# A change to a kernel

A Trainium2 kernel in Tile. Each change is traced through the code before it is run; then its result is given, and at the end why.

## The kernel

This version passes the check below.

~~~python
from contextlib import ExitStack
import numpy as np
import concourse.bass as bass
import concourse.tile as tile
from concourse import mybir
from concourse._compat import with_exitstack
F32 = mybir.dt.float32
U8 = mybir.dt.uint8
AF = mybir.ActivationFunctionType
ALU = mybir.AluOpType
AX = mybir.AxisListType
PSUM = bass.MemoryType.PSUM
P = 128
NT, FT = 8, 16
DI, DS, DC = 32, 16, 4
NQ = 4
NJ = DI * DS // P
DJ = DI // NJ
NG = 4
CG = P // NG
WIN = 8
ROWS = 4
NS = ROWS * P
BAND = 8
GN_EPS = 1e-5
BN_EPS = 1e-5
LN_MIN = 2.0**-6
def _constants(H):
    parts = {}
    neg = np.zeros((NJ, NQ, DJ, NQ, P), np.float32)
    red = np.zeros((P, NQ, NQ, DJ), np.float32)
    gsum = np.zeros((2, NQ, DS, 2, NJ, NQ, DJ), np.float32)
    for q in range(NQ):
        for e in range(DJ):
            neg[:, q, e, q, _state(e)] = -1.0
            red[_state(e), q, q, e] = 1.0
        for g in range(2):
            gsum[g, q, :, g, :, q, :] = 1.0
    parts["neg"] = neg.reshape(P, -1)
    parts["red"] = red.reshape(P, -1)
    parts["gsum"] = gsum.reshape(P, -1)
    parts["group"] = np.kron(np.eye(NG), np.full((CG, CG), 1.0 / CG)).astype(np.float32)
    parts["ident"] = np.eye(P, dtype=np.float32)
    parts["neghalf"] = np.full((P, CG), -0.5, np.float32)
    return _packed(parts)
def _state(e):
    return np.arange(DS) + P - DS if e == DJ - 1 else np.arange(DS) * (DJ - 1) + e
def _bilinear(n):
    m = n // WIN
    at = np.arange(n, dtype=np.float32) * np.float32((m - 1) / (n - 1))
    i0 = np.clip(np.floor(at).astype(np.int32), 0, m - 2)
    return i0, (at - i0.astype(np.float32)).astype(np.float32)
def _segments(n):
    i0, _ = _bilinear(n)
    return [(k, int(np.argmax(i0 == k)), int(np.argmax(i0 == k) + (i0 == k).sum())) for k in range(n // WIN - 1)]
def _upsampling(H):
    iy, fy = _bilinear(H)
    ix, fx = _bilinear(P)
    wx = np.zeros((P // WIN, P), np.float32)
    wx[ix, np.arange(P)] = 1.0 - fx
    wx[ix + 1, np.arange(P)] += fx
    up = np.zeros((2, 4, P // WIN, H // WIN, ROWS, P), np.float32)
    for h in range(H):
        y0, r = divmod(h, WIN)
        for y, f in ((iy[h], 1.0 - fy[h]), (iy[h] + 1, fy[h])):
            if f != 0:
                up[r // ROWS, y - y0 + 1, :, y0, r % ROWS] = f * wx
    return up.reshape(P, -1)
def _packed(parts):
    cols, at = {}, 0
    for name, a in parts.items():
        cols[name] = (at, at + a.shape[1])
        at += a.shape[1]
    return np.ascontiguousarray(np.concatenate(list(parts.values()), axis=1)), cols
def _mamba_layout(w):
    f32 = np.float32
    win, wcv, wx = w["in_proj_w"], w["conv1d_w"], w["x_proj_w"]
    def half(a):
        a = a.reshape(*a.shape[:-2], 2, NQ, NJ, DJ)
        return np.ascontiguousarray(np.swapaxes(a, -3, -2)).reshape(*a.shape[:-4], 2 * P)
    pin = np.zeros((P, NT, DI), f32)
    pcv = np.zeros((P, NT, DI), f32)
    pz = np.zeros((P, NT, DI), f32)
    for t in range(NT):
        pz[t * FT : (t + 1) * FT, t, :] = win[DI:, :].T
        for k in range(DC):
            s = t - (DC - 1) + k
            if s >= 0:
                pin[s * FT : (s + 1) * FT, t, :] = win[:DI, :].T
                pcv[s * FT : (s + 1) * FT, t, :] = wcv[:, 0, k][None, :]
    pdt1 = np.zeros((NJ, NQ, DJ, NJ, NQ, DJ), f32)
    pdt2 = np.zeros((NJ, NQ, DJ, NJ, NQ, DJ), f32)
    pb = np.zeros((NJ, NQ, DJ, NQ, DS), f32)
    pc = np.zeros((NJ, NQ, DJ, NQ, DS), f32)
    alog = np.zeros((NJ, NQ, DJ, NQ, P), f32)
    po = np.zeros((P, NT, DI), f32)
    by_d = wx.reshape(-1, NJ, DJ)
    for q in range(NQ):
        pdt1[:, q, :, :, q, :] = by_d[0][:, :, None, None]
        pdt2[:, q, :, :, q, :] = w["dt_proj_w"][:, 0].reshape(NJ, DJ)[None, None, :, :]
        pb[:, q, :, q, :] = by_d[1 : 1 + DS].transpose(1, 2, 0)
        pc[:, q, :, q, :] = by_d[1 + DS :].transpose(1, 2, 0)
        for e in range(DJ):
            alog[:, q, e, q, _state(e)] = w["A_log"].reshape(NJ, DJ, DS)[:, e, :]
    for t in range(NT):
        po[t * FT : (t + 1) * FT, t, :] = w["out_proj_w"]
    one = np.ones((NT, 1), f32)
    fold, fcols = _packed({"in": half(pin), "cv": half(pcv), "dt1": pdt1.reshape(P, P), "dt2": pdt2.reshape(P, P)})
    keep, kcols = _packed(
        {
            "z": half(pz),
            "xb": pb.reshape(P, -1),
            "xcm": pc.reshape(P, -1),
            "d": half(one * w["D"][None, :])[:P, None],
            "out": half(po).reshape(P, 2, P).transpose(2, 1, 0).reshape(P, -1),
            "conv_b": w["conv_b"][:, None],
            "conv1d_b": half(one * w["conv1d_b"][None, :])[:P, None],
            "dt_b": half(one * w["dt_proj_b"][None, :])[:P, None],
            "gn_w": w["gn_w"][:, None],
            "gn_b": w["gn_b"][:, None],
        }
    )
    return (
        {"conv": _conv_layout(w["conv_w"]), "fold": fold, "alog": alog.reshape(P, -1), "keep": keep},
        {"fold": fcols, "keep": kcols},
    )
def _conv_layout(w):
    return np.ascontiguousarray(w.transpose(1, 2, 3, 0).reshape(P, 9 * P))
def _load_band(nc, pool, src, r0, rows, H):
    xb = pool.tile([P, rows + 2, P + 2], F32, tag="band", name="band")
    lo, hi = max(r0 - 1, 0), min(r0 + rows + 1, H)
    nc.gpsimd.memset(xb[:, :, 0 : P + 2 : P + 1], 0.0)
    if lo == r0:
        nc.gpsimd.memset(xb[:, 0, :], 0.0)
    if hi == r0 + rows:
        nc.gpsimd.memset(xb[:, rows + 1, :], 0.0)
    nc.sync.dma_start(out=xb[:, lo - r0 + 1 : hi - r0 + 1, 1 : P + 1], in_=src[:, lo:hi, :])
    return xb
def _rstd(nc, pool, var, eps, tag):
    v = pool.tile([P, 1], F32, tag=tag + "v", name="rstd_v")
    r = pool.tile([P, 1], F32, tag=tag + "r", name="rstd_r")
    t = pool.tile([P, 1], F32, tag=tag + "t", name="rstd_t")
    nc.vector.tensor_scalar_add(v, var, eps)
    nc.scalar.activation(t, v, AF.Sqrt)
    nc.vector.reciprocal(r, t)
    nc.vector.tensor_tensor(t, r, r, ALU.mult)
    nc.vector.tensor_tensor(t, t, v, ALU.mult)
    nc.vector.tensor_scalar(t, t, -0.5, 1.5, ALU.mult, ALU.add)
    nc.vector.tensor_tensor(r, r, t, ALU.mult)
    return r
def _affine(nc, pool, mean, rstd, gamma, beta, tag):
    s = pool.tile([P, 1], F32, tag=tag + "s", name="aff_s")
    t = pool.tile([P, 1], F32, tag=tag + "b", name="aff_t")
    nc.vector.tensor_tensor(s, rstd, gamma, ALU.mult)
    nc.vector.tensor_tensor(t, mean, s, ALU.mult)
    nc.vector.tensor_tensor(t, beta, t, ALU.subtract)
    return s, t
def _layer_weights(nc, pool, dram, cols, con):
    kc = cols["keep"]
    conv = pool.tile([P, 9, P], F32, tag="conv", name="conv")
    nc.sync.dma_start(out=conv.rearrange("p a b -> p (a b)"), in_=dram["conv"])
    fold = pool.tile([P, cols["fold"]["dt2"][1]], F32, tag="fold", name="fold")
    nc.sync.dma_start(out=fold, in_=dram["fold"])
    keep = pool.tile([P, kc["gn_b"][1]], F32, tag="keep", name="keep")
    nc.sync.dma_start(out=keep, in_=dram["keep"])
    rep = pool.tile([P, NQ, P], F32, tag="rep", name="rep")
    nc.sync.dma_start(out=rep.rearrange("p a b -> p (a b)"), in_=dram["alog"])
    def f(name):
        a, b = cols["fold"][name]
        return fold[:, a:b]
    def k(name):
        a, b = kc[name]
        return keep[:, a:b]
    w_in = pool.tile([P, 2, P], F32, tag="w_in", name="w_in")
    nc.vector.tensor_tensor(w_in.rearrange("p a b -> p (a b)"), f("in"), f("cv"), ALU.mult)
    w_dt = pool.tile([P, P], F32, tag="w_dt", name="w_dt")
    nc.vector.tensor_tensor(w_dt, f("dt1"), f("dt2"), ALU.mult)
    flat = rep.rearrange("p a b -> p (a b)")
    nc.scalar.activation(flat, flat, AF.Exp)
    nc.vector.tensor_tensor(flat, flat, con["neg"], ALU.mult)
    return {
        "conv": conv,
        "in": w_in,
        "z": k("z").rearrange("p (a b) -> p a b", a=2),
        "dt": w_dt,
        "rep": rep,
        "xb": k("xb"),
        "xcm": k("xcm"),
        "d": k("d"),
        "out": k("out").rearrange("p (a b) -> p a b", a=2),
        "conv_b": k("conv_b"),
        "conv1d_b": k("conv1d_b"),
        "dt_b": k("dt_b"),
        "gn_w": k("gn_w"),
        "gn_b": k("gn_b"),
    }
SPAN = NT - 1
BAND_AT = -22.0
CONV_AT = (-12.75, -12.7, -11.6, -11.5, -11.35, -11.25, -11.2, -11.05, -10.85)
TURN_AT = -10.5
IN_AT = (-10.0, -9.75, -9.65, -9.05)
SILU_AT = -8.52
BC_AT = (-8.25, -7.45)
DT_AT = (-7.85, -6.7)
SOFTPLUS_AT = -5.62
PROD_AT = -6.85
OWN_AT = (-6.3, -5.8)
U_AT, OWN_U_AT = -5.0, -4.3
STORE_AT = -4.15
LOAD_AT, INJECT_AT = -3.7, -1.8
REP_AT = -1.2
SUM_AT = 0.35
D_AT = (1.25, 4.2)
V_AT = (3.79, 7.39)
OUT_AT, STATS_AT, KEEP_AT = 7.9, 12.5, 13.85
def _mamba(tc, src, w, con, dst, scratch, stats, H):
    nc = tc.nc
    ctx = ExitStack()
    bandp = ctx.enter_context(tc.tile_pool(name="bandp", bufs=2))
    seq = ctx.enter_context(tc.tile_pool(name="seq", bufs=2))
    tmp = ctx.enter_context(tc.tile_pool(name="tmp", bufs=2))
    st = ctx.enter_context(tc.tile_pool(name="st", bufs=1))
    ps_set = ctx.enter_context(tc.tile_pool(name="ps_set", bufs=3, space=PSUM))
    ps_y = ctx.enter_context(tc.tile_pool(name="ps_y", bufs=1, space=PSUM))
    ps_one = ctx.enter_context(tc.tile_pool(name="ps_one", bufs=1, space=PSUM))
    red = con["red"].rearrange("p (q d) -> p q d", q=NQ)
    gsum = con["gsum"].rearrange("p (g d) -> p g d", g=2)
    ntile = H // ROWS
    live = {}
    bands = {}
    def one():
        return ps_one.tile([P, NS], F32, tag="one", name="one")
    def band(k):
        b, r0 = divmod(k * ROWS, H)
        bands[k * ROWS // BAND] = _load_band(nc, bandp, src[b], r0, BAND, H)
    def conv(k, tap):
        if tap == 0:
            live[k] = {"py": one(), "band": bands[k * ROWS // BAND]}
        xb, py = live[k]["band"], live[k]["py"]
        r = (k * ROWS) % BAND
        kh, kw = divmod(tap, 3)
        nc.tensor.matmul(
            py.rearrange("p (r w) -> p r w", r=ROWS),
            lhsT=w["conv"][:, tap, :],
            rhs=xb[:, r + kh : r + kh + ROWS, kw : kw + P],
            start=(tap == 0),
            stop=(tap == 8),
        )
        if tap == 8:
            yc = live[k]["yc"] = tmp.tile([P, NS], F32, tag="yc", name="yc")
            nc.scalar.activation(yc, py, AF.Identity, bias=w["conv_b"])
    def turn(k):
        s = live[k]
        p = one()
        for r in range(ROWS):
            nc.tensor.transpose(p[:, r * P : (r + 1) * P], s["yc"][:, r * P : (r + 1) * P], con["ident"])
        s["y"] = tmp.tile([P, NS], F32, tag="y", name="y")
        nc.scalar.copy(s["y"], p)
    def project(k, i, g):
        s = live[k]
        if (i, g) == (0, 0):
            s["xc"] = seq.tile([P, 2, NS], F32, tag="xc", name="xc")
            s["zs"] = seq.tile([P, 2, NS], F32, tag="zs", name="zs", bufs=3)
        p = one()
        nc.tensor.matmul(p, lhsT=w[("in", "z")[i]][:, g, :], rhs=s["y"], start=True, stop=True)
        if i == 0:
            nc.scalar.activation(s["xc"][:, g, :], p, AF.Identity, bias=w["conv1d_b"])
        else:
            nc.scalar.copy(s["zs"][:, g, :], p)
    def silu(k):
        for name in ("xc", "zs"):
            nc.scalar.activation(live[k][name], live[k][name], AF.Silu)
    def step(k, g):
        s = live[k]
        if g == 0:
            s["dt"] = seq.tile([P, 2, NS], F32, tag="dt", name="dt")
        p = one()
        nc.tensor.matmul(p, lhsT=w["dt"], rhs=s["xc"][:, g, :], start=True, stop=True)
        nc.scalar.activation(s["dt"][:, g, :], p, AF.Identity, bias=w["dt_b"])
    def softplus(k):
        nc.scalar.activation(live[k]["dt"], live[k]["dt"], AF.Softplus)
    def scaled(k):
        s = live[k]
        u = s["u"] = seq.tile([P, 2, NS], F32, tag="u", name="u")
        nc.gpsimd.tensor_tensor(u, s["dt"], s["xc"], ALU.mult)
    def store(k):
        s = live[k]
        su = s["su"] = scratch.tile([NT, DJ, NJ, NS], F32, tag="su", name="su")
        for g in range(2):
            for j in range(NJ):
                nc.sync.dma_start(
                    out=su[g * NQ : (g + 1) * NQ, :, j, :].rearrange("q e s -> (q e) s"),
                    in_=s["u"][j * NQ * DJ : (j + 1) * NQ * DJ, g, :],
                )
        sb = s["sb"] = scratch.tile([NT - 1, DS, 2, NS], F32, tag="sb", name="sb")
        for i, at in enumerate((0, DS)):
            nc.sync.dma_start(
                out=sb[:, :, i].rearrange("t n s -> (t n) s"), in_=s["bc"][at : at + P - DS, i, :]
            )
    def inout(k, i):
        s = live[k]
        if i == 0:
            s["bc"] = tmp.tile([P, 2, NS], F32, tag="bc", name="bc")
        p = one()
        for g in range(2):
            nc.tensor.matmul(
                p[g * NQ * DS : (g + 1) * NQ * DS, :],
                lhsT=w[("xb", "xcm")[i]],
                rhs=s["xc"][:, g, :],
                start=True,
                stop=True,
            )
        nc.scalar.copy(s["bc"][:, i, :], p)
    def product(k):
        s = live[k]
        s["prod"] = tmp.tile([P, NS], F32, tag="prod", name="prod")
        nc.gpsimd.tensor_tensor(s["prod"], s["bc"][:, 0, :], s["bc"][:, 1, :], ALU.mult)
    def own(k, g):
        s = live[k]
        if g == 0:
            s["t1"] = seq.tile([P, 2, NS], F32, tag="t1", name="t1")
        p = one()
        nc.tensor.matmul(p, lhsT=gsum[:, g, :], rhs=s["prod"], start=True, stop=True)
        nc.scalar.copy(s["t1"][:, g, :], p)
    def own_u(k):
        s = live[k]
        nc.gpsimd.tensor_tensor(s["t1"], s["t1"], s["u"], ALU.mult)
        nc.scalar.activation(s["xc"], s["xc"], AF.Copy, scale=w["d"])
        nc.gpsimd.tensor_tensor(s["t1"], s["t1"], s["xc"], ALU.add)
    def load(k, t):
        s = live[k]
        n = P - DS
        ur = s["ur", t] = st.tile([P, NJ, NS], F32, tag="ur", name="ur", bufs=3)
        u = s["su"][t]
        nc.sync.dma_start(out=ur[:n], in_=u[: DJ - 1].unsqueeze(0).to_broadcast([DS, DJ - 1, NJ, NS]))
        nc.sync.dma_start(out=ur[n:], in_=u[DJ - 1].unsqueeze(0).to_broadcast([DS, NJ, NS]))
        m = s["bc", t] = st.tile([P, 2, NS], F32, tag="bcr", name="bcr", bufs=5)
        b = s["sb"][t]
        nc.sync.dma_start(out=m[:n], in_=b.unsqueeze(1).to_broadcast([DS, DJ - 1, 2, NS]))
        nc.sync.dma_start(out=m[n:], in_=b)
    def inject(k, t):
        s = live[k]
        b = s["h", t] = st.tile([P, NJ, NS], F32, tag="h", name="h", bufs=4)
        nc.gpsimd.tensor_tensor(b, s["ur", t], s["bc", t][:, 0].unsqueeze(1).to_broadcast([P, NJ, NS]), ALU.mult)
    def decay(k, t):
        s = live[k]
        g, q = divmod(t, NQ)
        a = s["a", t] = [ps_set.tile([P, 2, NS], F32, tag="set", name="set") for _ in range(2)]
        for j in range(NJ):
            r = slice(j * NQ * DJ, (j + 1) * NQ * DJ)
            nc.tensor.matmul(
                a[j // 2][:, j % 2, :],
                lhsT=w["rep"][r, q, :],
                rhs=s["dt"][r, g, :],
                start=True,
                stop=True,
                tile_position=(r.start, 0),
            )
        for x in a:
            nc.scalar.activation(x, x, AF.Exp)
    def token(k, t, jp):
        s = live[k]
        if jp == 0:
            s["r", t] = st.tile([P, NJ, NS], F32, tag="r", name="r", bufs=2)
        pt = s["a", t][jp]
        js = slice(2 * jp, 2 * jp + 2)
        nc.vector.tensor_tensor(pt, pt, s["h", t - 1][:, js, :], ALU.mult)
        nc.vector.tensor_tensor(
            s["r", t][:, js, :], pt, s["bc", t - 1][:, 1].unsqueeze(1).to_broadcast([P, 2, NS]), ALU.mult
        )
        if t < NT - 1:
            nc.vector.tensor_tensor(s["h", t][:, js, :], pt, s["h", t][:, js, :], ALU.add)
    def through(k, g):
        s = live[k]
        s["ys", g] = ps_y.tile([P, NS], F32, tag="ys", name="ys")
        nc.tensor.matmul(s["ys", g], lhsT=con["ident"], rhs=s["t1"][:, g, :], start=True, stop=False)
    def gather(k, t):
        s = live[k]
        g, q = divmod(t, NQ)
        r = s.pop(("r", t))
        for j in range(NJ):
            a = j * NQ * DJ
            nc.tensor.matmul(
                s["ys", g][a : a + NQ * DJ, :],
                lhsT=red[:, q, :],
                rhs=r[:, j, :],
                start=False,
                stop=(q == NQ - 1),
                tile_position=(0, a),
            )
    def gate(k, g):
        s = live[k]
        v = s["v", g] = seq.tile([P, NS], F32, tag=f"v{g}", name="v")
        nc.vector.tensor_tensor(v, s["ys", g], s["zs"][:, g, :], ALU.mult)
    def out(k):
        s = live[k]
        po = ps_y.tile([P, NS], F32, tag="ys", name="po")
        for r in range(ROWS):
            for g in range(2):
                nc.tensor.matmul(
                    po[:, r * P : (r + 1) * P],
                    lhsT=s["v", g][:, r * P : (r + 1) * P],
                    rhs=w["out"][:, g, :],
                    start=(g == 0),
                    stop=(g == 1),
                )
        o = s["o"] = tmp.tile([P, NS], F32, tag="o", name="o")
        nc.scalar.copy(o, po)
    def spread(k):
        nc.vector.bn_stats(stats[:, k // ntile, k % ntile, :], live[k]["o"])
    def keep(k):
        b, r0 = divmod(k * ROWS, H)
        nc.sync.dma_start(
            out=dst[b][:, r0 : r0 + ROWS, :].rearrange("p r w -> p (r w)"), in_=live.pop(k)["o"]
        )
    todo = []
    def put(k, at, f, *args):
        todo.append((k * SPAN + at, len(todo), f, (k, *args)))
    for k in range(len(src) * ntile):
        if k * ROWS % BAND == 0:
            put(k, BAND_AT, band)
        for tap in range(9):
            put(k, CONV_AT[tap], conv, tap)
        put(k, TURN_AT, turn)
        for n in range(4):
            put(k, IN_AT[n], project, *divmod(n, 2))
        put(k, SILU_AT, silu)
        for i in range(2):
            put(k, BC_AT[i], inout, i)
        for g in range(2):
            put(k, DT_AT[g], step, g)
        put(k, SOFTPLUS_AT, softplus)
        put(k, PROD_AT, product)
        put(k, U_AT, scaled)
        for g in range(2):
            put(k, OWN_AT[g], own, g)
        put(k, OWN_U_AT, own_u)
        put(k, STORE_AT, store)
        for t in range(NT - 1):
            put(k, LOAD_AT + t, load, t)
            put(k, INJECT_AT + t, inject, t)
        for t in range(1, NT):
            put(k, REP_AT + t, decay, t)
            for jp in range(2):
                put(k, t - 1 + jp / 2, token, t, jp)
            put(k, SUM_AT + t, gather, t)
        for g in range(2):
            put(k, D_AT[g], through, g)
            put(k, V_AT[g], gate, g)
        put(k, OUT_AT, out)
        put(k, STATS_AT, spread)
        put(k, KEEP_AT, keep)
    E = mybir.EngineType
    with tc.manual_schedule(engines={E.PE, E.Activation, E.DVE, E.Pool, E.SP}):
        for _, _, f, args in sorted(todo, key=lambda x: x[:2]):
            f(*args)
    ctx.close()
def _norm(nc, sp, pp, w, con, stats, b):
    mv = sp.tile([P, 2], F32, tag=f"mv{b}", name="mv")
    nc.vector.bn_aggr(mv, stats[:, b].rearrange("p a b -> p (a b)"))
    pm = pp.tile([P, 1], F32, tag="one", name="pm")
    nc.tensor.matmul(pm, lhsT=con["group"], rhs=mv[:, 0:1], start=True, stop=True)
    mean = sp.tile([P, 1], F32, tag=f"mean{b}", name="mean")
    nc.vector.tensor_copy(mean, pm)
    dev = sp.tile([P, 1], F32, tag=f"dev{b}", name="dev")
    nc.vector.tensor_tensor(dev, mv[:, 0:1], mean, ALU.subtract)
    nc.vector.tensor_tensor(dev, dev, dev, ALU.mult)
    nc.vector.tensor_tensor(dev, dev, mv[:, 1:2], ALU.add)
    pv = pp.tile([P, 1], F32, tag="one", name="pv")
    nc.tensor.matmul(pv, lhsT=con["group"], rhs=dev, start=True, stop=True)
    rstd = _rstd(nc, sp, pv, GN_EPS, f"gn{b}")
    return _affine(nc, sp, mean, rstd, w["gn_w"], w["gn_b"], f"gn{b}")
def _gates(tc, src, w, con, y, stats, wm, b1, up, dst, H):
    nc = tc.nc
    B = len(src)
    nh, nw = H // WIN, P // WIN
    npair = nw // 2
    with tc.tile_pool(name="dg", bufs=2) as dp, tc.tile_pool(name="dg1", bufs=1) as sp, tc.tile_pool(
        name="ps_t", bufs=2, space=PSUM
    ) as pst, tc.tile_pool(name="ps_g", bufs=1, space=PSUM) as psg:
        norm = [_norm(nc, sp, psg, w, con, stats, b) for b in range(B)]
        weights = sp.tile([P, nh, ROWS * P], F32, tag="up", name="up")
        nc.sync.dma_start(out=weights.rearrange("p y n -> p (y n)"), in_=up)
        hidden = []
        for b in range(B):
            h = sp.tile([CG, nh + 3, nw], F32, tag=f"hid{b}", name="hid")
            nc.gpsimd.memset(h, 0.0)
            hidden.append(h)
        order = [(b, y0) for b in range(B) for y0 in range(nh)]
        live = {at: {} for at in order}
        def by_row(a, windows=True):
            if windows:
                return a.rearrange("p x r w -> p r x w")
            return a.rearrange("p r (x w) -> p r x w", x=nw)
        def load(b, y0):
            s = live[b, y0]
            rows = slice(y0 * WIN, (y0 + 1) * WIN)
            s["g"] = dp.tile([P, WIN, P], F32, tag="g", name="g", bufs=4)
            nc.sync.dma_start(out=s["g"], in_=y[b][:, rows, :])
            s["xr"] = dp.tile([P, WIN, P], F32, tag="xr", name="xr", bufs=4)
            nc.sync.dma_start(out=s["xr"], in_=src[b][:, rows, :])
        def residual(b, y0):
            s = live[b, y0]
            g, xr = s.pop("g"), s.pop("xr")
            nc.scalar.activation(g, g, AF.Silu, bias=norm[b][1], scale=norm[b][0])
            s["x"] = dp.tile([P, nw, WIN, WIN], F32, tag="x1", name="x1", bufs=14)
            nc.gpsimd.tensor_tensor(by_row(s["x"]), by_row(xr, False), by_row(g, False), ALU.add)
        def turn(b, y0):
            s = live[b, y0]
            x = s["x"].rearrange("p x r w -> p (x r w)")
            pt = pst.tile([P, npair, P], F32, tag="pt", name="pt")
            for k in range(npair):
                nc.tensor.transpose(pt[:, k, :], x[:, k * P : (k + 1) * P], con["ident"])
            s["xt"] = dp.tile([P, npair, P], F32, tag="xt", name="xt")
            nc.vector.tensor_copy(s["xt"], pt)
            s["xq"] = dp.tile([P, npair, P], F32, tag="xq", name="xq")
            nc.scalar.activation(s["xq"], pt, AF.Square)
            sq = dp.tile([P, nw, WIN * WIN], F32, tag="sq", name="sq")
            nc.scalar.activation(sq.rearrange("p x r -> p (x r)"), x, AF.Square)
            s["nsq"] = dp.tile([P, nw], F32, tag="nsq", name="nsq")
            nc.vector.tensor_reduce(s["nsq"], sq, AX.X, ALU.add)
            nc.vector.tensor_scalar_mul(s["nsq"], s["nsq"], -0.5)
        def density(b, y0):
            s = live[b, y0]
            xt, xq, nsq = s.pop("xt"), s.pop("xq"), s.pop("nsq")
            pg = psg.tile([P, 2, 512], F32, tag="pg", name="pg")
            tiles = [(a, a * P // 2, g * CG) for g in range(NG) for a in range(2)]
            for a, pa, c0 in tiles:
                nc.tensor.matmul(
                    pg[c0 : c0 + CG, a, : npair * CG],
                    lhsT=con["neghalf"][pa : pa + P // 2, :],
                    rhs=xq[pa : pa + P // 2, :, c0 : c0 + CG],
                    start=True,
                    stop=False,
                )
            for k in range(npair):
                for a, pa, c0 in tiles:
                    xg = xt[pa : pa + P // 2, k, c0 : c0 + CG]
                    nc.tensor.matmul(
                        pg[c0 : c0 + CG, a, k * CG : (k + 1) * CG],
                        lhsT=xg,
                        rhs=xg,
                        start=False,
                        stop=(k == npair - 1),
                    )
            kk = s["kk"] = dp.tile([P, 2, npair, CG], F32, tag="kk", name="kk", bufs=3)
            nc.vector.tensor_tensor(
                kk,
                pg[:, :, : npair * CG].rearrange("p a (k d) -> p a k d", k=npair),
                nsq.rearrange("p (k a) -> p a k", a=2).unsqueeze(3).to_broadcast([P, 2, npair, CG]),
                ALU.add,
            )
            nc.gpsimd.tensor_scalar_min(kk, kk, 0.0)
            nc.scalar.activation(kk, kk, AF.Exp)
        def total(b, y0):
            s = live[b, y0]
            s["den"] = dp.tile([P, 2, npair], F32, tag="den", name="den")
            nc.vector.tensor_reduce(s["den"], s.pop("kk"), AX.X, ALU.add)
        def hide(b, y0):
            p = psg.tile([CG, nw], F32, tag="one", name="ph")
            nc.tensor.matmul(
                p, lhsT=wm["w1"], rhs=live[b, y0].pop("den").rearrange("p a k -> p k a"), start=True, stop=True
            )
            nc.scalar.activation(hidden[b][:, y0 + 1, :], p, AF.Relu, bias=b1, scale=1.0 / CG)
        def gate(b, y0):
            s = live[b, y0]
            p = psg.tile([P, P], F32, tag="one", name="pz")
            h = hidden[b][:, y0 : y0 + 4, :].rearrange("p y x -> p (y x)")
            for a in range(0, P, P // 2):
                nc.tensor.matmul(p[a : a + P // 2, :], lhsT=h, rhs=wm["w2"], start=True, stop=False)
                nc.tensor.matmul(p[a : a + P // 2, :], lhsT=wm["one"], rhs=wm["b2"], start=False, stop=True)
            s["e"] = dp.tile([P, P], F32, tag="e", name="e")
            nc.scalar.activation(s["e"], p, AF.Exp, scale=-1.0)
        def gain(b, y0):
            e = live[b, y0]["e"]
            nc.vector.tensor_scalar_add(e, e, 1.0)
            nc.vector.reciprocal(e, e)
            nc.vector.tensor_scalar_add(e, e, 0.5)
        def spread(b, y0):
            s = live[b, y0]
            pu = s["pu"] = pst.tile([P, 2 * ROWS, P], F32, tag="pt", name="pu")
            for n in range(2):
                q = slice(n * P // 2, (n + 1) * P // 2)
                nc.tensor.matmul(
                    pu[:, n * ROWS : (n + 1) * ROWS, :].rearrange("p r w -> p (r w)"),
                    lhsT=s["e"][q, :],
                    rhs=weights[q, y0, :],
                    start=True,
                    stop=True,
                )
        def apply(b, y0):
            s = live[b, y0]
            o = s["o"] = dp.tile([P, WIN, P], F32, tag="o", name="o")
            nc.vector.tensor_tensor(by_row(o, False), by_row(s["pu"], False), by_row(s["x"]), ALU.mult)
        def keep(b, y0):
            nc.sync.dma_start(out=dst[b][:, y0 * WIN : (y0 + 1) * WIN, :], in_=live.pop((b, y0))["o"])
        N = len(order)
        stages = ((0, turn), (1, density), (2, total), (3, hide), (5, gate), (6, gain), (6, spread), (7, apply), (7, keep))
        E = mybir.EngineType
        with tc.manual_schedule(engines={E.PE, E.Activation, E.DVE, E.Pool, E.SP}):
            for n in range(-6, N + 8):
                if n % 2 == 0:
                    for m in range(max(n + 4, 0), min(n + 6, N)):
                        load(*order[m])
                    for m in range(max(n + 2, 0), min(n + 4, N)):
                        residual(*order[m])
                for lag, stage in stages:
                    if 0 <= n - lag < N:
                        stage(*order[n - lag])
def _basic_block(tc, src, y, norm, x3, w1, w2, bn, out, B, H):
    nc = tc.nc
    pairs = BAND // 2
    with tc.tile_pool(name="bb", bufs=1) as cp, tc.tile_pool(name="bband", bufs=2) as bp, tc.tile_pool(
        name="ps_c", bufs=2, space=PSUM
    ) as pp:
        def combined():
            return bp.tile([P, 4, pairs, P + 2], F32, tag="comb", name="comb")
        bnc = cp.tile([P, 4], F32, tag="bnc", name="bnc")
        nc.sync.dma_start(out=bnc, in_=bn)
        ws = []
        for n, wd in enumerate((w1, w2)):
            room = [combined().rearrange("p a b c -> p (a b c)")[:, : 9 * P] for _ in range(2)]
            wt, sg = room
            nc.sync.dma_start(out=wt, in_=wd)
            nc.scalar.activation(sg, wt, AF.Sign)
            nc.vector.tensor_tensor(sg, sg, wt, ALU.subtract)
            nc.vector.tensor_tensor(wt, wt, sg, ALU.add)
            u = cp.tile([P, 4, 3, P], F32, tag=f"u{n}", name=f"u{n}")
            g = wt.rearrange("p (k t c) -> p k t c", k=3, t=3)
            half = sg.rearrange("p (k t c) -> p k t c", k=3, t=3)
            nc.vector.tensor_copy(u[:, 0:4:3], g[:, 0:3:2])
            nc.vector.tensor_tensor(half[:, 0], g[:, 0], g[:, 2], ALU.add)
            nc.vector.tensor_tensor(u[:, 1], half[:, 0], g[:, 1], ALU.add)
            nc.vector.tensor_tensor(u[:, 2], half[:, 0], g[:, 1], ALU.subtract)
            nc.vector.tensor_scalar_mul(u[:, 1:3], u[:, 1:3], 0.5)
            ws.append(u)
        Y = cp.tile([P, B, H, P], F32, tag="Y", name="Y")
        room = []
        for n in range(3):
            room.append(cp.tile([P, BAND + 2, P + 2], F32, tag=f"band{n}", name="band"))
            nc.gpsimd.memset(room[n][:, :, 0 : P + 2 : P + 1], 0.0)
        bands = [(b, r0) for b in range(B) for r0 in range(0, H, BAND)]
        def span(k):
            r0 = bands[k][1]
            return room[k % 3], 1 if r0 == 0 else 0, BAND + 1 if r0 + BAND == H else BAND + 2
        def border(k):
            xb, lo, hi = span(k)
            if lo == 1:
                nc.gpsimd.memset(xb[:, 0, :], 0.0)
            if hi == BAND + 1:
                nc.gpsimd.memset(xb[:, BAND + 1, :], 0.0)
        def combine(k):
            xb = span(k)[0]
            v = combined()
            d = [xb[:, n : n + BAND - 1 : 2, :] for n in range(4)]
            for i, (m, n, op) in enumerate(((0, 2, ALU.subtract), (1, 2, ALU.add), (2, 1, ALU.subtract), (1, 3, ALU.subtract))):
                nc.gpsimd.tensor_tensor(v[:, i], d[m], d[n], op)
            return v
        def conv(u, v, b, r0, stats):
            m = pp.tile([P, 4, pairs, P], F32, tag="m", name="m")
            for i in (1, 2, 0, 3):
                for kw in range(3):
                    nc.tensor.matmul(
                        m[:, i],
                        lhsT=u[:, i, kw, :],
                        rhs=v[:, i, :, kw : kw + P],
                        start=(kw == 0),
                        stop=(kw == 2),
                    )
            m1 = bp.tile([P, pairs, P], F32, tag="m1", name="m1")
            nc.scalar.copy(m1, m[:, 1])
            rows = Y[:, b, r0 : r0 + BAND, :]
            y0, y1 = rows[:, 0:BAND:2, :], rows[:, 1:BAND:2, :]
            nc.vector.tensor_tensor(y0, m1, m[:, 2], ALU.add)
            nc.vector.tensor_tensor(y1, m1, m[:, 2], ALU.subtract)
            nc.vector.tensor_tensor(y0, y0, m[:, 0], ALU.add)
            nc.vector.tensor_tensor(y1, y1, m[:, 3], ALU.subtract)
            for n in range(BAND // ROWS):
                nc.vector.bn_stats(
                    stats[:, (b * H + r0) // ROWS + n, :],
                    rows[:, n * ROWS : (n + 1) * ROWS, :].rearrange("p r w -> p (r w)"),
                )
        def affine(stats, n):
            mv = cp.tile([P, 2], F32, tag=f"mv{n}", name="mv")
            nc.vector.bn_aggr(mv, stats.rearrange("p a b -> p (a b)"))
            rstd = _rstd(nc, cp, mv[:, 1:2], BN_EPS, f"bn{n}")
            return _affine(nc, cp, mv[:, 0:1], rstd, bnc[:, 2 * n : 2 * n + 1], bnc[:, 2 * n + 1 : 2 * n + 2], f"bn{n}")
        def rest():
            return bp.tile([P, BAND + 2, P], F32, tag="xs", name="xs")
        def convolve(u, load, make, n):
            stats = cp.tile([P, B * H // ROWS, 6], F32, tag="st", name="st")
            v = {}
            for k in range(-3, len(bands)):
                for ahead, f in ((3, load), (2, make)):
                    if 0 <= k + ahead < len(bands):
                        f(k + ahead)
                if 0 <= k + 1 < len(bands):
                    v[k + 1] = combine(k + 1)
                if k >= 0:
                    conv(u, v.pop(k), *bands[k], stats)
            return affine(stats, n)
        rests = {}
        def load(k):
            b, r0 = bands[k]
            xb, lo, hi = span(k)
            rows = slice(r0 - 1 + lo, r0 - 1 + hi)
            border(k)
            nc.sync.dma_start(out=xb[:, lo:hi, 1 : P + 1], in_=y[b][:, rows, :])
            rests[k] = rest()[:, lo:hi, :]
            nc.sync.dma_start(out=rests[k], in_=src[b][:, rows, :])
        def residual(k):
            b, r0 = bands[k]
            xb, lo, hi = span(k)
            x = xb[:, lo:hi, 1 : P + 1]
            nc.scalar.activation(x, x, AF.Silu, bias=norm[b][1], scale=norm[b][0])
            nc.gpsimd.tensor_tensor(x, x, rests.pop(k), ALU.add)
            nc.scalar.dma_start(out=x3[b][:, r0 : r0 + BAND, :], in_=xb[:, 1 : BAND + 1, 1 : P + 1])
        s1, t1 = convolve(ws[0], load, residual, 0)
        def normalised(k):
            b, r0 = bands[k]
            hb, lo, hi = span(k)
            border(k)
            if lo == 0:
                nc.gpsimd.tensor_copy(hb[:, 0:2, 1 : P + 1], span(k - 1)[0][:, BAND : BAND + 2, 1 : P + 1])
                lo = 2
            nc.scalar.activation(
                hb[:, lo:hi, 1 : P + 1], Y[:, b, r0 + lo - 1 : r0 + hi - 1, :], AF.Relu, bias=t1, scale=s1
            )
        s2, t2 = convolve(ws[1], lambda k: None, normalised, 1)
        for k, (b, r0) in enumerate(bands):
            if k % 2 == 0:
                xr = rest()[:, :BAND, :]
            else:
                xr = combined().rearrange("p a b c -> p (a b c)")[:, : BAND * P].rearrange("p (r w) -> p r w", r=BAND)
            nc.sync.dma_start(out=xr, in_=x3[b][:, r0 : r0 + BAND, :])
            nc.vector.scalar_tensor_tensor(xr, Y[:, b, r0 : r0 + BAND, :], s2, xr, ALU.mult, ALU.add)
            nc.scalar.activation(xr, xr, AF.Relu, bias=t2)
            nc.scalar.dma_start(out=out[b, :, r0 : r0 + BAND, :], in_=xr)
@with_exitstack
def _program(ctx, tc, d, cols, out):
    nc = tc.nc
    B, _, H, _ = d["x"].shape
    dram = ctx.enter_context(tc.tile_pool(name="dram", bufs=1, space=bass.MemoryType.DRAM))
    x2 = [dram.tile([P, H, P], F32, tag=f"x2_{b}", name=f"x2_{b}") for b in range(B)]
    x3 = [dram.tile([P, H, P], F32, tag=f"x3_{b}", name=f"x3_{b}") for b in range(B)]
    scratch = ctx.enter_context(tc.tile_pool(name="scratch", bufs=3, space=bass.MemoryType.DRAM))
    npool = ctx.enter_context(tc.tile_pool(name="norm", bufs=1))
    with tc.tile_pool(name="const", bufs=1) as cp, tc.tile_pool(name="wts", bufs=1) as wp:
        cc = cols["const"]
        ct = cp.tile([P, cc["neghalf"][1]], F32, tag="ct", name="ct")
        nc.sync.dma_start(out=ct, in_=d["const"])
        con = {k: ct[:, a:b] for k, (a, b) in cc.items()}
        w1 = cp.tile([P, CG], F32, tag="w1", name="w1")
        nc.sync.dma_start(out=w1, in_=d["w1t"])
        w2 = cp.tile([CG, 2 * P + P // 2], F32, tag="w2", name="w2")
        nc.sync.dma_start(out=w2, in_=d["w2b"])
        b1 = cp.tile([CG, 1], F32, tag="b1", name="b1")
        nc.sync.dma_start(out=b1, in_=d["b1"])
        wm = {"w1": w1, "w2": w2[:, :P], "b2": w2[:, P : 2 * P], "one": w2[:, 2 * P :]}
        y = [dram.tile([P, H, P], F32, tag=f"y_{b}", name=f"y_{b}") for b in range(B)]
        def layer(src, n):
            w = _layer_weights(nc, wp, {k: d[f"L{n}_{k}"] for k in ("conv", "fold", "alog", "keep")}, cols[n], con)
            stats = wp.tile([P, B, H // ROWS, 6], F32, tag="stats", name="stats")
            _mamba(tc, src, w, con, y, scratch, stats, H)
            return w, stats
        x = [d["x"][b] for b in range(B)]
        w, stats = layer(x, 0)
        _gates(tc, x, w, con, y, stats, wm, b1, d["up"], x2, H)
        w, stats = layer(x2, 2)
        with tc.tile_pool(name="ps_n", bufs=1, space=PSUM) as pp:
            norm = [_norm(nc, npool, pp, w, con, stats, b) for b in range(B)]
    _basic_block(tc, x2, y, norm, x3, d["L3_w1"], d["L3_w2"], d["L3_bn"], out, B, H)
def _host_layout(inputs):
    x = np.ascontiguousarray(inputs["x"])
    dev, cols = {"x": x}, {}
    dev["const"], cols["const"] = _constants(x.shape[2])
    for n in (0, 2):
        pre = f"L{n}_conv_"
        arrays, cols[n] = _mamba_layout({k[len(pre) :]: np.asarray(v) for k, v in inputs.items() if k.startswith(pre)})
        dev.update({f"L{n}_{k}": v for k, v in arrays.items()})
    dev["w1t"] = np.ascontiguousarray(np.asarray(inputs["L1_conv_w1"]).T)
    w2b = np.zeros((CG, 2 * P + P // 2), np.float32)
    w2b[:, :P] = np.asarray(inputs["L1_conv_w2"]).T
    w2b[0, P : 2 * P] = np.asarray(inputs["L1_conv_b2"])
    w2b[:, 2 * P :] = 1.0
    dev["w2b"] = w2b
    dev["b1"] = np.ascontiguousarray(np.asarray(inputs["L1_conv_b1"])[:, None])
    dev["up"] = _upsampling(x.shape[2])
    for k in ("w1", "w2"):
        dev[f"L3_{k}"] = _conv_layout(np.asarray(inputs[f"L3_conv_{k}"]))
    dev["L3_bn"] = np.ascontiguousarray(
        np.stack([np.asarray(inputs[f"L3_conv_{k}"]) for k in ("gamma1", "beta1", "gamma2", "beta2")], axis=1)
    )
    return dev, cols
def kernel(**inputs):
    import concourse.bacc as _bacc
    from concourse.bass_utils import run_bass_kernel_spmd as _run
    dev, cols = _host_layout(inputs)
    nc = _bacc.Bacc("TRN2", target_bir_lowering=False, num_devices=1)
    arrays, aps = {}, {}
    for name, a in dev.items():
        arrays[f"in_{name}_dram"] = a
        aps[name] = nc.dram_tensor(f"in_{name}_dram", a.shape, mybir.dt.from_np(a.dtype), kind="ExternalInput").ap()
    out = nc.dram_tensor("out_0_dram", dev["x"].shape, F32, kind="ExternalOutput").ap()
    with tile.TileContext(nc) as tc:
        _program(tc, aps, cols, out)
    r = _run(nc, [arrays], core_ids=[0])
    return r.results[0]["out_0_dram"]
~~~

## The check

Each version is built for the chip and then run in the instruction-level simulator with its race detector on. The run must end, and the outputs must be finite and agree with the reference within bounds. A version can fail by a data race, a semaphore race, a deadlock, NaN or inf, wrong values, a read of memory that it has not written, or a refusal by the build. The simulator fills memory that was never written with NaN and refuses most reads of bytes that still belong to an earlier tile. Tile gives a tile its slot at its first write; tiles of one tag take their slots in the order in which the code first writes them, while other ready work may be reordered; a deadlock over slots is found when the kernel is built.

## Change 1, to the kernel above

~~~diff
--- before.py
+++ after.py
@@ -478,7 +478,7 @@
     with tc.tile_pool(name="dg", bufs=2) as dp, tc.tile_pool(name="dg1", bufs=1) as sp, tc.tile_pool(
         name="ps_t", bufs=2, space=PSUM
     ) as pst, tc.tile_pool(name="ps_g", bufs=1, space=PSUM) as psg:
-        norm = [_norm(nc, sp, psg, w, con, stats, b) for b in range(B)]
+        norm = {}
         weights = sp.tile([P, nh, ROWS * P], F32, tag="up", name="up")
         nc.sync.dma_start(out=weights.rearrange("p y n -> p (y n)"), in_=up)
         hidden = []
@@ -503,7 +503,7 @@
             s = live[b, y0]
             g, xr = s.pop("g"), s.pop("xr")
             nc.scalar.activation(g, g, AF.Silu, bias=norm[b][1], scale=norm[b][0])
-            s["x"] = dp.tile([P, nw, WIN, WIN], F32, tag="x1", name="x1", bufs=14)
+            s["x"] = dp.tile([P, nw, WIN, WIN], F32, tag="x1", name="x1", bufs=15)
             nc.gpsimd.tensor_tensor(by_row(s["x"]), by_row(xr, False), by_row(g, False), ALU.add)
         def turn(b, y0):
             s = live[b, y0]
@@ -515,15 +515,17 @@
             nc.vector.tensor_copy(s["xt"], pt)
             s["xq"] = dp.tile([P, npair, P], F32, tag="xq", name="xq")
             nc.scalar.activation(s["xq"], pt, AF.Square)
-            sq = dp.tile([P, nw, WIN * WIN], F32, tag="sq", name="sq")
-            nc.scalar.activation(sq.rearrange("p x r -> p (x r)"), x, AF.Square)
-            s["nsq"] = dp.tile([P, nw], F32, tag="nsq", name="nsq")
-            nc.vector.tensor_reduce(s["nsq"], sq, AX.X, ALU.add)
+            s["sq"] = dp.tile([P, nw, WIN * WIN], F32, tag="sq", name="sq")
+            nc.scalar.activation(s["sq"].rearrange("p x r -> p (x r)"), x, AF.Square)
+        def norms(b, y0):
+            s = live[b, y0]
+            s["nsq"] = dp.tile([P, nw], F32, tag="nsq", name="nsq", bufs=3)
+            nc.vector.tensor_reduce(s["nsq"], s.pop("sq"), AX.X, ALU.add)
             nc.vector.tensor_scalar_mul(s["nsq"], s["nsq"], -0.5)
-        def density(b, y0):
-            s = live[b, y0]
-            xt, xq, nsq = s.pop("xt"), s.pop("xq"), s.pop("nsq")
-            pg = psg.tile([P, 2, 512], F32, tag="pg", name="pg")
+        def gram(b, y0):
+            s = live[b, y0]
+            xt, xq = s.pop("xt"), s.pop("xq")
+            pg = s["pg"] = psg.tile([P, 2, 512], F32, tag="pg", name="pg")
             tiles = [(a, a * P // 2, g * CG) for g in range(NG) for a in range(2)]
             for a, pa, c0 in tiles:
                 nc.tensor.matmul(
@@ -543,6 +545,9 @@
                         start=False,
                         stop=(k == npair - 1),
                     )
+        def distance(b, y0):
+            s = live[b, y0]
+            pg, nsq = s.pop("pg"), s.pop("nsq")
             kk = s["kk"] = dp.tile([P, 2, npair, CG], F32, tag="kk", name="kk", bufs=3)
             nc.vector.tensor_tensor(
                 kk,
@@ -551,26 +556,32 @@
                 ALU.add,
             )
             nc.gpsimd.tensor_scalar_min(kk, kk, 0.0)
+        def density(b, y0):
+            kk = live[b, y0]["kk"]
             nc.scalar.activation(kk, kk, AF.Exp)
         def total(b, y0):
             s = live[b, y0]
             s["den"] = dp.tile([P, 2, npair], F32, tag="den", name="den")
             nc.vector.tensor_reduce(s["den"], s.pop("kk"), AX.X, ALU.add)
         def hide(b, y0):
-            p = psg.tile([CG, nw], F32, tag="one", name="ph")
+            s = live[b, y0]
+            s["ph"] = psg.tile([CG, nw], F32, tag="one", name="ph")
             nc.tensor.matmul(
-                p, lhsT=wm["w1"], rhs=live[b, y0].pop("den").rearrange("p a k -> p k a"), start=True, stop=True
+                s["ph"], lhsT=wm["w1"], rhs=s.pop("den").rearrange("p a k -> p k a"), start=True, stop=True
             )
-            nc.scalar.activation(hidden[b][:, y0 + 1, :], p, AF.Relu, bias=b1, scale=1.0 / CG)
+        def hide_relu(b, y0):
+            nc.scalar.activation(hidden[b][:, y0 + 1, :], live[b, y0].pop("ph"), AF.Relu, bias=b1, scale=1.0 / CG)
         def gate(b, y0):
             s = live[b, y0]
-            p = psg.tile([P, P], F32, tag="one", name="pz")
+            p = s["pz"] = psg.tile([P, P], F32, tag="two", name="pz")
             h = hidden[b][:, y0 : y0 + 4, :].rearrange("p y x -> p (y x)")
             for a in range(0, P, P // 2):
                 nc.tensor.matmul(p[a : a + P // 2, :], lhsT=h, rhs=wm["w2"], start=True, stop=False)
                 nc.tensor.matmul(p[a : a + P // 2, :], lhsT=wm["one"], rhs=wm["b2"], start=False, stop=True)
+        def gate_exp(b, y0):
+            s = live[b, y0]
             s["e"] = dp.tile([P, P], F32, tag="e", name="e")
-            nc.scalar.activation(s["e"], p, AF.Exp, scale=-1.0)
+            nc.scalar.activation(s["e"], s.pop("pz"), AF.Exp, scale=-1.0)
         def gain(b, y0):
             e = live[b, y0]["e"]
             nc.vector.tensor_scalar_add(e, e, 1.0)
@@ -595,16 +606,34 @@
         def keep(b, y0):
             nc.sync.dma_start(out=dst[b][:, y0 * WIN : (y0 + 1) * WIN, :], in_=live.pop((b, y0))["o"])
         N = len(order)
-        stages = ((0, turn), (1, density), (2, total), (3, hide), (5, gate), (6, gain), (6, spread), (7, apply), (7, keep))
+        stages = (
+            (3, density),
+            (6, hide_relu),
+            (8, gate_exp),
+            (1, norms),
+            (2, distance),
+            (0, turn),
+            (4, total),
+            (9, gain),
+            (10, apply),
+            (10, keep),
+            (1, gram),
+            (7, gate),
+            (5, hide),
+            (9, spread),
+        )
         E = mybir.EngineType
         with tc.manual_schedule(engines={E.PE, E.Activation, E.DVE, E.Pool, E.SP}):
-            for n in range(-6, N + 8):
+            for n in range(-6, N + 11):
                 if n % 2 == 0:
                     for m in range(max(n + 4, 0), min(n + 6, N)):
                         load(*order[m])
                     for m in range(max(n + 2, 0), min(n + 4, N)):
                         residual(*order[m])
                 for lag, stage in stages:
+                    if stage is gram and 0 <= n + 6 < N and order[n + 6][1] == 0:
+                        b = order[n + 6][0]
+                        norm[b] = _norm(nc, sp, psg, w, con, stats, b)
                     if 0 <= n - lag < N:
                         stage(*order[n - lag])
 def _basic_block(tc, src, y, norm, x3, w1, w2, bn, out, B, H):
@@ -690,14 +719,16 @@
         def convolve(u, load, make, n):
             stats = cp.tile([P, B * H // ROWS, 6], F32, tag="st", name="st")
             v = {}
-            for k in range(-3, len(bands)):
-                for ahead, f in ((3, load), (2, make)):
-                    if 0 <= k + ahead < len(bands):
-                        f(k + ahead)
-                if 0 <= k + 1 < len(bands):
-                    v[k + 1] = combine(k + 1)
-                if k >= 0:
-                    conv(u, v.pop(k), *bands[k], stats)
+            E = mybir.EngineType
+            with tc.manual_schedule(engines={E.PE, E.Activation, E.DVE, E.Pool, E.SP}):
+                for k in range(-3, len(bands)):
+                    for ahead, f in ((3, load), (2, make)):
+                        if 0 <= k + ahead < len(bands):
+                            f(k + ahead)
+                    if 0 <= k + 1 < len(bands):
+                        v[k + 1] = combine(k + 1)
+                    if k >= 0:
+                        conv(u, v.pop(k), *bands[k], stats)
             return affine(stats, n)
         rests = {}
         def load(k):
@@ -714,7 +745,7 @@
             x = xb[:, lo:hi, 1 : P + 1]
             nc.scalar.activation(x, x, AF.Silu, bias=norm[b][1], scale=norm[b][0])
             nc.gpsimd.tensor_tensor(x, x, rests.pop(k), ALU.add)
-            nc.scalar.dma_start(out=x3[b][:, r0 : r0 + BAND, :], in_=xb[:, 1 : BAND + 1, 1 : P + 1])
+            nc.sync.dma_start(out=x3[b][:, r0 : r0 + BAND, :], in_=xb[:, 1 : BAND + 1, 1 : P + 1])
         s1, t1 = convolve(ws[0], load, residual, 0)
         def normalised(k):
             b, r0 = bands[k]
~~~

### Trace

1. Hunks in order.
- `norm = {}` replaces the eager list.
- `x1` goes from 14 to 15 slots.
- `turn` loses its reduction to `norms`; `sq` becomes `s["sq"]`, and `nsq` gets 3 slots.
- `density` splits into `gram` (PE, `pg`), `distance` (DVE and Pool, `kk`) and `density` (Exp).
- `hide` splits off `hide_relu`. `gate` splits off `gate_exp`, and its PSUM tile moves from tag `one` to a new tag `two`.
- The stage table has new lags and a new order, the loop's end bound becomes `N + 11`, and `_norm` is called inside the manual schedule, just before `gram`.
- `convolve` gets a manual schedule around its loop.
- The x3 store moves from `nc.scalar` to `nc.sync`.

2. PSUM banks in `_gates`. `pt` is [128, 8, 128] fp32, 4 KiB or two banks, times 2 slots: four banks. `pu` shares that tag and size. `pg` takes two, `one` takes one and `two` takes one. The total is 8 of the 8 banks that the Trainium skill's PSUM page gives. `_mamba` closed its PSUM pools with `ctx.close()`, so it fits exactly.

3. SBUF space. Growth is one `x1` slot of 16·64·4 = 4096 bytes and one `nsq` slot. With H=128 (H is not printed), `dg` holds g 16, xr 16, x1 60, xt 8, xq 8, sq 8, kk 6, o 8 and about 2 KiB more: about 132. `up` is 32, and constants and weights are about 22. That is near 188 KiB against about 208 KiB, so the margin is not close.

4. Are names and norms ready before use? `norm[b]` is made when `order[n + 6][1] == 0`. For b=0 that is n=-6, the first trip. The first `residual` with work is n=-2 (range(0, 2)), while n=-4 gives range(0, 0). For b=1 with nh=16, the norm is at n=10 and `residual` of m=16 is at n=14. The test sits outside `0 <= n - lag < N`, so it runs at negative n too. Stats come from the finished `_mamba`, and the next layer's `stats` tile is written only after these reads.

5. Slots under a fixed per-engine order: where each tile's slot is released by accesses that stand earlier in program order, the build finds no cycle over slots. Trip n runs load, residual, density(n-3), hide_relu(n-6), gate_exp(n-8), norms(n-1), distance(n-2), turn(n), total(n-4), gain(n-9), apply(n-10), keep, norm, gram(n-1), gate(n-7), hide(n-5), spread(n-9).
- `g`, `xr`: at n=0 loads 4 and 5 come before residual 2 and 3; alive are 2..5, four of four.
- `x1`: at n=20 residual allocates 22 and 23; apply last did 9 at n=19. Alive are 10..23, 14 of 15.
- `xt`, `xq`: turn(n) allocates while gram(n-1) is still to come: 2 of 2. turn(n+1) follows that gram.
- `sq`: norms(n-1) precedes turn(n).
- `nsq`: norms(n-1) comes while distance(n-2) waits: 2 of 3.
- `kk`: distance(n-2) comes while n-3 and n-4 are alive, total(n-4) being later: exactly 3 of 3.
- `den`: total(n-4) with n-5 alive: 2 of 2.
- `e`: gate_exp(n-8) with n-9 alive until spread: 2 of 2.
- `pg`: distance(n-2) reads before gram(n-1) writes: one slot suffices.

6. `pt` with two writers. Middle trip: pt(n), pu(n-9), pt(n+1), pu(n-8). pt(n) is read inside `turn`. pu(n-9) is read by `apply` at n+1, before `spread` at n+1 writes pu(n-8). In the tail, n ≥ N, only pu remains: pu(N-9) takes the slot of pt(N-1), and pu(N-8) follows apply of N-10 at trip N. At the start, n<9, only pt exists. No cycle.

7. Tag `one`, a single slot, with `_norm` in between. `hide` at trip n writes ph; `hide_relu` at n+1 reads it, and the norm of n+1 comes after that and before `hide` of n+1. Within `_norm`, pm is read by `tensor_copy(mean, pm)` before the pv matmul, and pv by the add in `_rstd`. Every wait points backwards in program order. `two`: gate at n, gate_exp at n+1, then gate at n+1; clean.

8. Does `gate` read hidden rows that are not yet made? It reads `hidden[b][:, y0 : y0 + 4, :]`, rows for y0-1..y0+2. At trip m+7, `hide_relu` (second in the trip) has done m+1, so row y0+2 is still missing; the old lags (3 and 5) had it. This is the serious suspicion.
Row y0+3 of `hidden` holds zero from `nc.gpsimd.memset(h, 0.0)`, so nothing is unwritten. The weight for slot 3 would need `y - y0 + 1 == 3`, thus iy+1 = y0+2. For h = 8·y0+7 and H=128, at = (8·y0+7)·15/127 = 0.945·y0 + 0.827, below y0+1; so iy ≤ y0 and the largest y is y0+1. For general H, (8·y0+7)(m-1)/(8m-1) is also below y0+1. Slot 3 of `up` is therefore all zero, and e there is a finite sigmoid of b2 plus 0.5. Zero times finite adds nothing. At the last block, y0=15, the row is padding anyway. The later write of that row by hide_relu(m+2) is a tracked WAR on the tile.

9. Last trip: keep has lag 10, so the last item N-1 finishes at n=N+9, and `range(-6, N + 11)` ends at N+10. Every popped key (`g`, `xr`, `xt`, `xq`, `sq`, `nsq`, `pg`, `ph`, `pz`, `den`, `kk`) is set by an earlier stage and `live.pop` comes last.

10. Accumulation in `gram` and `gate`. The instructions are unchanged. pg's two row tiles (pa 0 and 64) go to different banks `a`, and each c0 is its own quadrant, so one start per bank and quadrant opens the group. pz's halves sit in different quadrants. DVE, ACT and PE never share the banks of `one` and `two` unordered, since Tile orders same-bank pairs.

11. `convolve` in fixed order. Trip k: load(k+3), make(k+2), combine(k+1), conv(k). room[(k+3)%3] was band k, last read by combine(k) in trip k-1 and by the x3 store in trip k-2. `xs`: k+3 and k+2 alive, 2 of 2; xs(k+1) was consumed in trip k-1. `comb`: v[k+1] with v[k] alive, 2 of 2; v[k-1] was read by conv(k-1). `m`: two slots of four banks, read inside `conv`.
In the second pass `normalised(k+2)` copies rows from band k+1, whose room is rewritten only by k+4. `st` is reused with one slot after the first `affine` read it; that read lies outside the block but before it in the code, and t1 feeds the second block's first activation.

12. The x3 store on `nc.sync`: SP issues loads of k+3, then the store of k+2 waiting for Pool's add, then loads of k+4 into band k+1's room after combine(k+1). All waits point backwards. fp32 to fp32 without a cast is legal on HWDGE. The final read of x3 is ordered by Tile through the DRAM tile; the skill says the queue alone does not order a DMA that reads what an earlier DMA wrote, and the dependency tracker supplies the wait.

13. Weighing. No fault was found. Among the tightest places are `kk` at 3 of 3 and PSUM at 8 of 8. The riskiest access is `gate` reading a row before its `hide_relu`, closed by the memset and by the zero fourth slot in `_upsampling`. The forecast is a pass, with some doubt left for how the builder joins `_norm` and the code outside the blocks with the fixed order.

Verdict before the run: it passes the check (chance of passing: 88 in 100).

### Result

The version passed the check. It also gave the right result on a Trainium2 chip.

## Why change 1 passed

A near version deadlocked:

~~~text
DeadlockException: Deadlock detected!
Tile keep_22551 (needed by I-22552, InstDMACopy from kernel.py::165) is waiting for a slot of tag 'keep' (without tag= or offset=, a tile's tag is its name) of pool 'wts' (bufs=1); all of that tag's slots are held by keep_86.
Tile pm_20089 (needed by I-20090, InstMatmult from kernel.py::462) is waiting for a slot of tag 'one' of pool 'ps_g' (bufs=1); all of that tag's slots are held by ph_20074.
If the tiles on a line above must be live at the same time, raise bufs= for their tag or give some of them another tag.
  line 836, in kernel: with tile.TileContext(nc) as tc:
~~~

From that version to this one:

~~~diff
--- before.py
+++ after.py
@@ -630,9 +630,9 @@
                         load(*order[m])
                     for m in range(max(n + 2, 0), min(n + 4, N)):
-                        b = order[m][0]
-                        if b not in norm:
-                            norm[b] = _norm(nc, sp, psg, w, con, stats, b)
                         residual(*order[m])
                 for lag, stage in stages:
+                    if stage is gram and 0 <= n + 6 < N and order[n + 6][1] == 0:
+                        b = order[n + 6][0]
+                        norm[b] = _norm(nc, sp, psg, w, con, stats, b)
                     if 0 <= n - lag < N:
                         stage(*order[n - lag])
~~~

The easiest place to break was the single PSUM slot of tag `one`, which `ph` shares with `_norm`'s `pm` and `pv`. `hide` fills it late in a trip and `hide_relu` empties it only in the next trip.

The rule comes from the message and the text of the check: under a fixed order, a tile cannot take a slot whose last reader stands behind work that waits for that tile.

The near version called `_norm` just before `residual`, at the head of a trip. If H is 128, the first residual of image 1 comes at n=14, with `ph` of item 8 still unread. `pm_20089` then waits for "tag 'one'", "held by ph_20074". That slot's reader, `hide_relu`, likely stands on the scalar engine behind `_rstd`'s Sqrt and the residual's Silu, which both need `pm`. The `keep_86` line is likely downstream: layer 0's `keep` tile stays held because image 1's `_norm`, which reads `gn_w` and `gn_b` from it, never finishes.

In this version `if stage is gram and 0 <= n + 6 < N and order[n + 6][1] == 0:` puts `_norm` after `(6, hide_relu)` and before `(5, hide)`. The slot is free there, and image 1's norm (n=10 for that H) precedes its residual. Image 0's norm, at n=-6, meets no `ph`.

The trace in hindsight. Step 7 decided it: `hide_relu` reads `ph` before the norm of that trip, and `hide` follows; step 4 added that each norm precedes its residual. The recounts of steps 2, 5, 6, 8, 9 and 11 hold. 

Step 13 chose the `gate` read as riskiest, while the near run broke at the slot that step 7 had closed. The pass settles the doubt over joining `_norm` to the fixed order, and the stated chip run settles that this version is right on the chip. Step 3's space sum and the trip numbers took H=128, which is not printed; step 8 argued for general H.

To carry over. When a PSUM tile's write and read are split over two trips of a fixed schedule, check every other user of that one-slot tag: it must not stand between that write and that read in issue order when the read stands behind work that waits for it.
